# Hash-routed mixture of experts with token shift and sigmoid receptance gate

A Trainium2 kernel in raw Bass, and a series of changes to it. Each change is traced through the code, then its result is given.

Phase one walks 16 groups of 512 tokens. The scalar and vector engines blend each token with its predecessor into `mix` and split it into high and low float32r parts, the tensor engine sums three products per chunk into four `acc` banks, and the scalar engine's sigmoids go to `gates` in DRAM. Between chunks the vector engine advances the generator `routing`, which with matmuls into `rt_bank` turns token ids into expert slots and leaves row indices in `row_tok` and `row_pair`. The second phase loops over 16 experts: gpsimd gathers rows, the tensor engine runs the up and down products with a squared relu between them, and the gated result plus the input is scattered to `out`. Every engine has its own queue, and counting semaphores alone order them; phase-two buffers reuse the space of the phase-one tensors.

## The inputs

The reference program's inputs, by name, type and shape:

~~~text
x: float32 [8, 1024, 512]
itok_BxS_2_50255: int32 [8, 1024]
cond_1024: float32 [8, 512]
L0_cond_time_maa_k: float32 [512]
L0_cond_time_maa_r: float32 [512]
L0_cond_w_recept: float32 [512, 512]
L0_cond_w_key: float32 [16, 512, 1024]
L0_cond_w_value: float32 [16, 1024, 512]
~~~

## The kernel

This version passes the check below.

~~~python
import math
from contextlib import ExitStack
import concourse.bass as bass
from concourse import mybir
F32 = mybir.dt.float32
F32R = mybir.dt.float32r
BF16 = mybir.dt.bfloat16
I32 = mybir.dt.int32
ALU = mybir.AluOpType
ACT = mybir.ActivationFunctionType
AX_X = mybir.AxisListType.X
HASH_PRIME = 5099
P = 128
RAW_SLOTS = 3
H_SLOTS = 3
X_SLOTS = 3
BLOCK = 32
MIX_SLOTS = 5
WARM = 10
def moe_token_shift(nc, x, pairs, xs_t, ids, maa_k, maa_r, w_recept_t, w_key, w_value, out, gates):
    B, T = ids.shape
    E, D, F = w_key.shape
    N = B * T
    C = N // E
    J = N // P
    ST = C // P
    A = N // P
    G = N // C
    Q = P // BLOCK
    DQ = D // Q
    SB = C // BLOCK
    GB = T // C
    KD, KF = D // P, F // P
    assert E & (E - 1) == 0 and E * C == N and T & (T - 1) == 0 and T % J == 0 and T % C == 0
    assert D == 512 and F == 2 * D and ST == KD == Q == 4 and KF == 8 and G == 16
    assert DQ == KD * BLOCK
    unhash = pow(HASH_PRIME, -1, E)
    CHUNK = F
    FPC = CHUNK // D
    NCH = KD + KF // FPC
    N_CONST = 8
    PE_COUNT, PE_DROP, PE_INVERT, PE_SPREAD = 11, 21, 40, 42
    DVE_ROUTE = (6, 8, 13, 15, 17, 18, 23, 24, 25, 27, 28, 29, 31, 32, 33, 35, 36, 41, 43)
    FIRST_XK = (60, 61, 62, 63)
    FIRST_KEY = (46, 49, 52, 55)
    with ExitStack() as ctx:
        def sb(name, shape, dt):
            return ctx.enter_context(nc.sbuf_tensor(name, shape, dt))
        def psum(name):
            return ctx.enter_context(nc.psum_tensor(name, [P, 512], F32))
        def sem(name):
            return ctx.enter_context(nc.semaphore(name))
        ident = sb("ident", [P, P], F32)
        maar = sb("maar", [P, KD], F32)
        keep_r = sb("keep_r", [P, KD], F32)
        warm = sb("warm", [P, 512], BF16)
        maak = sb("maak", [P, KD], F32)
        sigmoid_table = sb("sigmoid_table", [P, 1], F32)
        mask = sb("mask", [P, A], F32)
        row_tok = sb("row_tok", [P, A], I32)
        row_pair = sb("row_pair", [P, E * SB], I32)
        raw = sb("raw", [P, RAW_SLOTS, CHUNK], F32)
        gate = sb("gate", [P, ST, D], F32)
        phase1_words = []
        with ExitStack() as phase1:
            def p1(name, shape, dt=F32):
                phase1_words.append(math.prod(shape[1:]))
                return phase1.enter_context(nc.sbuf_tensor(name, shape, dt))
            xT = p1("xT", [P, X_SLOTS, KD, 1 + C])
            wr_raw = p1("wr_raw", [P, KD, D])
            wr_hi = p1("wr_hi", [P, KD, D], F32R)
            wr_lo = p1("wr_lo", [P, KD, D], F32R)
            mix = p1("mix", [P, MIX_SLOTS, C])
            xr_hi = p1("xr_hi", [P, 2, KD, C], F32R)
            xr_lo = p1("xr_lo", [P, 2, KD, C], F32R)
        pair_odd = sb("pair_odd", [P, SB, 2 * DQ], F32)
        wv_hi = sb("wv_hi", [P, KF, D], F32R)
        wv_lo = sb("wv_lo", [P, KF, D], F32R)
        hid = sb("hid", [P, H_SLOTS, C], F32)
        h_hi = sb("h_hi", [P, KF, C], F32R)
        h_lo = sb("h_lo", [P, KF, C], F32R)
        sb("phase1_rest", [P, sum(phase1_words) - 4 * KF * C - H_SLOTS * C - SB * 2 * DQ], F32)
        with ExitStack() as routing:
            def rt(name, shape, dt=F32):
                return routing.enter_context(nc.sbuf_tensor(name, shape, dt))
            residue = rt("residue", [P, E], I32)
            residue_b = rt("residue_b", [P, E], BF16)
            segment = rt("segment", [P, E, J], BF16)
            onehot = rt("onehot", [P, E, J], BF16)
            cum = rt("cum", [P, E, J])
            prod = rt("prod", [P, E, J])
            tri = rt("tri", [P, P], BF16)
            ones = rt("ones", [P, P], BF16)
            totals = rt("totals", [P, E], BF16)
            drop_total = rt("drop_total", [P, 1], BF16)
            index_b = rt("index_b", [P, P, J], BF16)
            index_j = rt("index_j", [P, J], BF16)
            oh_b = rt("oh_b", [P, P, J], BF16)
            oh_a = rt("oh_a", [P, A, J], BF16)
            oh_aw = rt("oh_aw", [P, 2, A, J], BF16)
            b_b = rt("b_b", [P, J], BF16)
            a_b = rt("a_b", [P, J], BF16)
            wide = {name: rt(name, [P, J], dt) for name, dt in (
                ("id_i", I32), ("id_low", I32), ("id_low_b", BF16), ("e_i", I32), ("e_f", F32),
                ("slot_keep", F32), ("within", F32), ("keep", F32), ("drop", F32), ("drop_cum", F32),
                ("drop_rank", F32), ("slot_drop", F32), ("slot_diff", F32), ("slot_i", I32),
                ("b_i", I32), ("a_i", I32), ("ones_j", F32))}
            slot_base = rt("slot_base", [P, E])
            off = rt("off", [P, E])
            filled = rt("filled", [P, E])
            empty = rt("empty", [P, E])
            empty_incl = rt("empty_incl", [P, E])
            empty_excl = rt("empty_excl", [P, E])
            lane = rt("lane", [P, 1])
            slot_pos = rt("slot_pos", [P, ST])
            select = rt("select", [P, Q, Q, BLOCK])
            lane_i = rt("lane_i", [P, 1], I32)
            quarter_i = rt("quarter_i", [P, 1], I32)
            quarter = rt("quarter", [P, 1])
            tok_j = rt("tok_j", [P, A])
            tok_f = rt("tok_f", [P, A])
        id_i = wide["id_i"][:, :]
        wk_hi = sb("wk_hi", [P, KD, F], F32R)
        wk_lo = sb("wk_lo", [P, KD, F], F32R)
        xrow = sb("xrow", [P, ST, D], F32)
        pair_even = sb("pair_even", [P, SB, 2 * DQ], F32)
        prev_t = sb("prev_t", [P, 2, C], F32)
        cur_t = sb("cur_t", [P, 2, C], F32)
        xk_hi = sb("xk_hi", [P, KD, C], F32R)
        xk_lo = sb("xk_lo", [P, KD, C], F32R)
        pair = [pair_even, pair_odd]
        acc = [psum(f"acc{i}") for i in range(4)]
        rt_bank = psum("rt_bank")
        count_ps = rt_bank[:, 0:2 * E]
        drop_ps = rt_bank[:, 2 * E:2 * E + 1]
        inv_ps = rt_bank[:, P:P + 2 * A]
        tok_ps = rt_bank[:, 2 * P:2 * P + Q * A]
        s_ids = sem("s_ids")
        s_maar = sem("s_maar")
        s_warm = sem("s_warm")
        s_keep = sem("s_keep")
        s_maak = sem("s_maak")
        s_wrec = [sem(f"s_wrec{k}") for k in range(KD)]
        s_raw = [sem(f"s_raw{i}") for i in range(RAW_SLOTS)]
        s_x = [[sem(f"s_x{b}{k}") for k in range(KD)] for b in range(X_SLOTS)]
        s_store = [sem(f"s_store{t}") for t in range(ST)]
        s_cur = [sem(f"s_cur{t}") for t in range(ST)]
        s_pair = [sem(f"s_pair{b}") for b in range(2)]
        s_gat = [sem(f"s_gat{t}") for t in range(ST)]
        s_scat = [sem(f"s_scat{t}") for t in range(ST)]
        s_zero = sem("s_zero")
        s_ident = sem("s_ident")
        s_table = sem("s_table")
        s_const = sem("s_const")
        s_index = sem("s_index")
        s_route = sem("s_route")
        s_totals = sem("s_totals")
        s_drops = sem("s_drops")
        s_count = sem("s_count")
        s_oh = sem("s_oh")
        s_inv = sem("s_inv")
        s_tok = sem("s_tok")
        s_spread = sem("s_spread")
        s_rows = sem("s_rows")
        s_wrhi = sem("s_wrhi")
        s_wrlo = sem("s_wrlo")
        s_base = sem("s_base")
        s_mix = sem("s_mix")
        s_rhi = sem("s_rhi")
        s_rlo = sem("s_rlo")
        s_R = sem("s_R")
        s_sig = sem("s_sig")
        s_whi = sem("s_whi")
        s_wlo = sem("s_wlo")
        s_block = sem("s_block")
        s_xdiff = sem("s_xdiff")
        s_xk = sem("s_xk")
        s_xhi = sem("s_xhi")
        s_xlo = sem("s_xlo")
        s_U = sem("s_U")
        s_relu = sem("s_relu")
        s_sq = sem("s_sq")
        s_hhi = sem("s_hhi")
        s_hlo = sem("s_hlo")
        s_D = sem("s_D")
        s_y = sem("s_y")
        s_res = sem("s_res")
        block = ctx.enter_context(nc.Block())
        @block.sync
        def _(sp):
            def load_group(g, k):
                if g >= X_SLOTS:
                    sp.wait_ge(s_mix, KD * (g - X_SLOTS) + k + 1)
                first = g * C + g // GB
                sp.dma_start(xT[:, g % X_SLOTS, k, :],
                             xs_t[k * P:(k + 1) * P, first:first + 1 + C]).then_inc(
                                 s_x[g % X_SLOTS][k], 16)
            def store_gates(g):
                for t in range(ST):
                    sp.wait_ge(s_sig, g * ST + t + 1)
                    sp.dma_start(gates[g * C + t * P:g * C + (t + 1) * P, :],
                                 gate[:, t, :]).then_inc(s_store[t], 16)
            key = w_key.rearrange("e (k p) f -> e k p f", p=P)
            value = w_value.rearrange("e (c i p) d -> e c p i d", p=P, i=FPC)
            def load_weight(n):
                e, c = divmod(n, NCH)
                if n >= RAW_SLOTS:
                    sp.wait_ge(s_wlo, n - RAW_SLOTS + 1)
                slot = raw[:, n % RAW_SLOTS, :]
                if c < KD:
                    sp.dma_start(slot, key[e, c]).then_inc(s_raw[n % RAW_SLOTS], 16)
                else:
                    sp.dma_start(slot.rearrange("p (i d) -> p i d", i=FPC),
                                 value[e, c - KD]).then_inc(s_raw[n % RAW_SLOTS], 16)
            for k in range(KD):
                load_group(0, k)
                if k > 0:
                    sp.dma_start(wr_raw[:, k, :], w_recept_t[k * P:(k + 1) * P, :]).then_inc(s_wrec[k], 16)
            for k in range(KD):
                load_group(1, k)
            sp.dma_start(id_i, ids.rearrange("b (q j) -> (b q) j", j=J)).then_inc(s_ids, 16)
            sp.dma_start(maak[:, :], maa_k[:, :]).then_inc(s_maak, 16)
            for n in range(RAW_SLOTS):
                load_weight(n)
            for k in range(KD):
                load_group(2, k)
            for g in range(G):
                if g + X_SLOTS < G:
                    for k in range(KD):
                        load_group(g + X_SLOTS, k)
                for c in range(KD):
                    if FIRST_KEY[c] // KD == g:
                        load_weight(RAW_SLOTS + c)
                store_gates(g)
            for n in range(RAW_SLOTS + KD, E * NCH):
                load_weight(n)
        @block.gpsimd
        def _(pool):
            small_ints = {"allow_small_or_imprecise_dtypes": True}
            pool.memset(warm[:, :], 0.0).then_inc(s_warm, 1)
            pool.memset(ident[:, :], 0.0).then_inc(s_zero, 1)
            pool.wait_ge(s_zero, 1)
            pool.affine_select(out=ident[:, :], in_=ident[:, :], compare_op=ALU.not_equal, fill=1.0,
                               base=0, pattern=[[-1, P]], channel_multiplier=1).then_inc(s_ident, 1)
            pool.iota(residue[:, :], [[unhash, E]], base=0, channel_multiplier=0).then_inc(s_table, 1)
            pool.wait_ge(s_maar, 16)
            pool.tensor_scalar(keep_r[:, :], maar[:, :], -1.0, 1.0, ALU.mult, ALU.add).then_inc(s_keep, 1)
            pool.memset(segment[:, :, :], 1.0).then_inc(s_zero, 1)
            pool.wait_ge(s_zero, 2)
            pool.memset(segment[:, :, 0:1], 0.0).then_inc(s_table, 1)
            pool.memset(tri[:, :], 1.0).then_inc(s_zero, 1)
            pool.memset(ones[:, :], 1.0).then_inc(s_const, 1)
            pool.wait_ge(s_zero, 3)
            pool.affine_select(out=tri[:, :], in_=tri[:, :], compare_op=ALU.is_gt, fill=0.0,
                               base=0, pattern=[[1, P]], channel_multiplier=-1).then_inc(s_const, 1)
            pool.iota(slot_base[:, :], [[C, E]], base=-1, channel_multiplier=0,
                      **small_ints).then_inc(s_const, 1)
            pool.memset(wide["ones_j"][:, :], 1.0).then_inc(s_const, 1)
            pool.iota(lane[:, :], [[0, 1]], base=0, channel_multiplier=1,
                      **small_ints).then_inc(s_const, 1)
            pool.iota(lane_i[:, :], [[0, 1]], base=0, channel_multiplier=1).then_inc(s_const, 1)
            pool.iota(slot_pos[:, :], [[P, ST]], base=0, channel_multiplier=1,
                      **small_ints).then_inc(s_const, 1)
            pool.iota(index_j[:, :], [[1, J]], base=0, channel_multiplier=0,
                      **small_ints).then_inc(s_const, 1)
            pool.iota(index_b[:, :, :], [[1, P], [0, J]], base=0, channel_multiplier=0,
                      **small_ints).then_inc(s_index, 1)
            def gather(table, e, t, rows, dst, s):
                a = e * ST + t
                pool.indirect_dma_start(dst, None, table,
                                        bass.IndirectOffsetOnAxis(rows[:, a:a + 1], 0)).then_inc(s, 16)
            def gather_cur(e, t):
                if e > 0:
                    pool.wait_ge(s_scat[t], 16 * e)
                gather(x, e, t, row_tok, xrow[:, t, :], s_cur[t])
            def gather_gate(e, t):
                if e > 0:
                    pool.wait_ge(s_res, (e - 1) * ST + t + 1)
                gather(gates, e, t, row_tok, gate[:, t, :], s_gat[t])
            def gather_pairs(e):
                if e >= 2:
                    pool.wait_ge(s_block, 2 * KD * (e - 1))
                for i in range(SB):
                    a = e * SB + i
                    pool.indirect_dma_start(pair[e % 2][:, i, :], None, pairs,
                                            bass.IndirectOffsetOnAxis(row_pair[:, a:a + 1], 0)).then_inc(
                                                s_pair[e % 2], 16)
            def scatter(e, t):
                a = e * ST + t
                pool.wait_ge(s_res, e * ST + t + 1)
                pool.indirect_dma_start(out, bass.IndirectOffsetOnAxis(row_tok[:, a:a + 1], 0),
                                        xrow[:, t, :], None).then_inc(s_scat[t], 16)
            pool.wait_ge(s_rows, 1)
            gather_pairs(0)
            for t in range(ST):
                gather_cur(0, t)
            pool.wait_ge(s_mix, G * KD)
            gather_pairs(1)
            for t in range(ST):
                pool.wait_ge(s_store[t], 16 * G)
            for t in range(ST):
                gather_gate(0, t)
            for e in range(E):
                if e + 2 < E:
                    gather_pairs(e + 2)
                for t in range(ST):
                    scatter(e, t)
                    if e + 1 < E:
                        gather_gate(e + 1, t)
                        if t > 0:
                            gather_cur(e + 1, t - 1)
                if e + 1 < E:
                    gather_cur(e + 1, ST - 1)
            for t in range(ST):
                pool.wait_ge(s_scat[t], 16 * E)
        def weight_dst(n, key, value):
            c = n % NCH
            return key[:, c, :] if c < KD else value[:, (c - KD) * FPC:(c - KD + 1) * FPC, :].rearrange(
                "p i d -> p (i d)")
        @block.scalar
        def _(act):
            def base_xr(n):
                g, k = divmod(n, KD)
                act.wait_ge(s_x[g % X_SLOTS][k], 16 * (g // X_SLOTS + 1))
                if g == 0:
                    act.wait_ge(s_keep, 1)
                if n >= MIX_SLOTS:
                    act.wait_ge(s_rlo, n - MIX_SLOTS + 1)
                act.activation(mix[:, n % MIX_SLOTS, :], xT[:, g % X_SLOTS, k, 1:1 + C], ACT.Copy,
                               scale=keep_r[:, k:k + 1]).then_inc(s_base, 1)
            def split_xr(g, k):
                n = g * KD + k
                act.wait_ge(s_mix, n + 1)
                if g >= 2:
                    act.wait_ge(s_R, ST * (g - 1))
                act.copy(xr_hi[:, g % 2, k, :], mix[:, n % MIX_SLOTS, :]).then_inc(s_rhi, 1)
            def sigmoids(g):
                for t in range(ST):
                    act.wait_ge(s_R, g * ST + t + 1)
                    if g > 0:
                        act.wait_ge(s_store[t], 16 * g)
                    act.activation(gate[:, t, :], acc[t][:, :], ACT.Sigmoid).then_inc(s_sig, 1)
            def split_weight(n):
                e, c = divmod(n, NCH)
                act.wait_ge(s_raw[n % RAW_SLOTS], 16 * (n // RAW_SLOTS + 1))
                if n == 0:
                    act.wait_ge(s_rows, 1)
                if e > 0 and c == 0:
                    act.wait_ge(s_U, KF * e)
                if e > 0 and c == KD:
                    act.wait_ge(s_D, ST * e)
                act.copy(weight_dst(n, wk_hi, wv_hi), raw[:, n % RAW_SLOTS, :]).then_inc(s_whi, 1)
            def split_xk(e, k):
                act.wait_ge(s_xk, e * KD + k + 1)
                if e > 0:
                    act.wait_ge(s_U, KF * e)
                act.copy(xk_hi[:, k, :], prev_t[:, k % 2, :]).then_inc(s_xhi, 1)
            def relu(n):
                act.wait_ge(s_U, n + 1)
                if n >= H_SLOTS:
                    act.wait_ge(s_hlo, n - H_SLOTS + 1)
                act.activation(hid[:, n % H_SLOTS, :], acc[n % 4][:, :], ACT.Relu).then_inc(s_relu, 1)
            def split_hidden(n):
                act.wait_ge(s_sq, n + 1)
                act.copy(h_hi[:, n % KF, :], hid[:, n % H_SLOTS, :]).then_inc(s_hhi, 1)
            def split_w_recept(k):
                act.wait_ge(s_wrec[k], 16)
                act.copy(wr_hi[:, k, :], wr_raw[:, k, :]).then_inc(s_wrhi, 1)
            act.dma_start(wr_raw[:, 0, :], w_recept_t[0:P, :]).then_inc(s_wrec[0], 16)
            act.dma_start(maar[:, :], maa_r[:, :]).then_inc(s_maar, 16)
            act.wait_ge(s_ident, 1)
            act.activation(sigmoid_table[:, :], ident[:, 0:1], ACT.Sigmoid)
            for k in range(KD):
                base_xr(k)
                split_w_recept(k)
                split_xr(0, k)
            base_xr(KD)
            for g in range(G):
                for k in range(KD):
                    if g + 1 < G:
                        if (g + 1) * KD + k + 1 < G * KD:
                            base_xr((g + 1) * KD + k + 1)
                        split_xr(g + 1, k)
                    if g * KD + k in FIRST_KEY:
                        split_weight(FIRST_KEY.index(g * KD + k))
                    if g * KD + k == FIRST_XK[0]:
                        split_xk(0, 0)
                        split_xk(0, 1)
                    elif g * KD + k in FIRST_XK[1:3]:
                        split_xk(0, 1 + FIRST_XK.index(g * KD + k))
                    if k == min(g, KD - 1):
                        sigmoids(g)
            for e in range(E):
                for m in range(KF):
                    n = e * KF + m
                    relu(n)
                    if m > 0:
                        split_hidden(n - 1)
                    if m < NCH - KD:
                        split_weight(e * NCH + KD + m)
                split_hidden(n)
                if e + 1 < E:
                    w = (e + 1) * NCH
                    for k in range(KD):
                        split_weight(w + k)
                        split_xk(e + 1, k)
        @block.vector
        def _(dve):
            steps = [0]
            v = {name: t[:, :] for name, t in wide.items()}
            def step(ins, read_next=True):
                steps[0] += 1
                ins.then_inc(s_route, 1)
                if read_next:
                    dve.wait_ge(s_route, steps[0])
            def over_j(w):
                return w[:, :].unsqueeze(2).to_broadcast([P, w.shape[1], J])
            def over(w, n):
                return w.unsqueeze(1).to_broadcast([P, n, w.shape[1]])
            def by_slots(w):
                return w[:, :, :].rearrange("p e j -> p j e")
            def routing():
                dve.wait_ge(s_table, 1)
                step(dve.tensor_scalar(residue[:, :], residue[:, :], E - 1, None, ALU.bitwise_and))
                step(dve.tensor_copy(residue_b[:, :], residue[:, :]), False)
                dve.wait_ge(s_ids, 16)
                step(dve.tensor_scalar(v["id_low"], v["id_i"], E - 1, None, ALU.bitwise_and))
                step(dve.tensor_copy(v["id_low_b"], v["id_low"]))
                step(dve.tensor_tensor(onehot[:, :, :], over(v["id_low_b"], E), over_j(residue_b),
                                       ALU.is_equal))
                yield
                dve.wait_ge(s_table, 2)
                dve.wait_ge(s_const, N_CONST)
                step(dve.tensor_tensor_scan(cum[:, :, :].rearrange("p e j -> p (e j)"),
                                            segment[:, :, :].rearrange("p e j -> p (e j)"),
                                            onehot[:, :, :].rearrange("p e j -> p (e j)"), 0.0,
                                            ALU.mult, ALU.add))
                dve.tensor_copy(totals[:, :], cum[:, :, J - 1]).then_inc(s_totals, 1)
                step(dve.tensor_scalar(v["e_i"], v["id_low"], HASH_PRIME % E, None, ALU.mult))
                step(dve.tensor_scalar(v["e_i"], v["e_i"], E - 1, None, ALU.bitwise_and))
                step(dve.tensor_copy(v["e_f"], v["e_i"]), False)
                yield
                dve.wait_ge(s_count, 1)
                step(dve.tensor_tensor(off[:, :], count_ps[:, 0:E], slot_base[:, :], ALU.add), False)
                step(dve.tensor_scalar(filled[:, :], count_ps[:, E:2 * E], float(C), None, ALU.min))
                step(dve.tensor_tensor(cum[:, :, :], cum[:, :, :], over_j(off), ALU.add), False)
                step(dve.tensor_scalar(empty[:, :], filled[:, :], -1.0, float(C), ALU.mult, ALU.add))
                yield
                step(dve.tensor_tensor(prod[:, :, :], cum[:, :, :], onehot[:, :, :], ALU.mult), False)
                step(dve.tensor_tensor_scan(empty_incl[:, :], v["ones_j"][:, 0:E], empty[:, :], 0.0,
                                            ALU.mult, ALU.add))
                yield
                step(dve.tensor_reduce(v["slot_keep"], by_slots(prod), AX_X, ALU.add), False)
                step(dve.tensor_tensor(empty_excl[:, :], empty_incl[:, :], empty[:, :], ALU.subtract))
                yield
                step(dve.scalar_tensor_tensor(v["within"], v["e_f"], -float(C), v["slot_keep"],
                                              ALU.mult, ALU.add))
                step(dve.tensor_scalar(v["drop"], v["within"], float(C), None, ALU.is_ge))
                step(dve.tensor_tensor_scan(v["drop_cum"], v["ones_j"], v["drop"], 0.0, ALU.mult,
                                            ALU.add))
                dve.tensor_copy(drop_total[:, :], v["drop_cum"][:, J - 1:J]).then_inc(s_drops, 1)
                step(dve.tensor_scalar(v["keep"], v["within"], float(C), None, ALU.is_lt), False)
                yield
                dve.wait_ge(s_count, 2)
                step(dve.tensor_scalar(v["drop_rank"], v["drop_cum"], drop_ps[:, 0:1], -1.0,
                                       ALU.add, ALU.add))
                step(dve.tensor_tensor(prod[:, :, :], over(v["drop_rank"], E), over_j(empty_excl),
                                       ALU.is_ge))
                yield
                step(dve.tensor_tensor(prod[:, :, :], prod[:, :, :], over_j(filled), ALU.mult))
                yield
                step(dve.tensor_reduce(v["slot_drop"], by_slots(prod), AX_X, ALU.add))
                yield
                step(dve.tensor_tensor(v["slot_drop"], v["slot_drop"], v["drop_rank"], ALU.add))
                step(dve.tensor_tensor(v["slot_diff"], v["slot_keep"], v["slot_drop"], ALU.subtract))
                step(dve.tensor_tensor(v["slot_diff"], v["slot_diff"], v["keep"], ALU.mult))
                step(dve.tensor_tensor(v["slot_i"], v["slot_diff"], v["slot_drop"], ALU.add))
                step(dve.tensor_scalar(v["a_i"], v["slot_i"], P.bit_length() - 1, None,
                                       ALU.logical_shift_right), False)
                step(dve.tensor_scalar(v["b_i"], v["slot_i"], P - 1, None, ALU.bitwise_and))
                step(dve.tensor_copy(a_b[:, :], v["a_i"]), False)
                step(dve.tensor_copy(b_b[:, :], v["b_i"]))
                yield
                dve.wait_ge(s_index, 1)
                for q in range(4):
                    js = slice(q * J // 4, (q + 1) * J // 4)
                    step(dve.tensor_tensor(oh_b[:, :, js], over(b_b[:, js], P), index_b[:, :, js],
                                           ALU.is_equal), q == 3)
                    yield
                step(dve.tensor_tensor(oh_a[:, :, :], over(a_b[:, :], A), index_b[:, 0:A, :],
                                       ALU.is_equal))
                yield
                step(dve.tensor_scalar(oh_aw[:, 0, :, :], oh_a[:, :, :], lane[:, 0:1], None,
                                       ALU.mult), False)
                yield
                dve.tensor_tensor(oh_aw[:, 1, :, :], oh_a[:, :, :], over(index_j[:, :], A),
                                  ALU.mult).then_inc(s_oh, 1)
                step(dve.tensor_tensor(mask[:, :].rearrange("p (e t) -> p e t", t=ST),
                                       slot_pos[:, :].unsqueeze(1).to_broadcast([P, E, ST]),
                                       filled[:, :].unsqueeze(2).to_broadcast([P, E, ST]), ALU.is_lt),
                     False)
                yield
                dve.wait_ge(s_ident, 1)
                step(dve.tensor_copy(select[:, :, :, :],
                                     ident[:, :].rearrange("p (b r) -> p b r", b=Q).unsqueeze(2)
                                     .to_broadcast([P, Q, Q, BLOCK])), False)
                dve.wait_ge(s_inv, 1)
                step(dve.tensor_copy(tok_j[:, :], inv_ps[:, A:2 * A]))
                dve.scalar_tensor_tensor(tok_f[:, :], inv_ps[:, 0:A], float(J), tok_j[:, :],
                                         ALU.mult, ALU.add).then_inc(s_tok, 1)
                dve.wait_ge(s_tok, 1)
                step(dve.tensor_copy(row_tok[:, :], tok_f[:, :]))
                step(dve.tensor_scalar(quarter_i[:, :], lane_i[:, :], BLOCK.bit_length() - 1, None,
                                       ALU.logical_shift_right))
                step(dve.tensor_copy(quarter[:, :], quarter_i[:, :]))
                yield
                dve.wait_ge(s_spread, 1)
                dve.tensor_scalar(row_pair[:, :].rearrange("p (a b) -> p b a", b=Q),
                                  tok_ps[:, :].rearrange("p (b a) -> p b a", b=Q), float(Q),
                                  quarter[:, 0:1], ALU.mult, ALU.add).then_inc(s_rows, 1)
                yield
            def mix_xr(g, k):
                n = g * KD + k
                slot = mix[:, n % MIX_SLOTS, :]
                dve.wait_ge(s_base, n + 1)
                dve.scalar_tensor_tensor(slot, xT[:, g % X_SLOTS, k, 0:C], maar[:, k:k + 1], slot,
                                         ALU.mult, ALU.add).then_inc(s_mix, 1)
            def split_xr(n):
                g, k = divmod(n, KD)
                dve.wait_ge(s_rhi, n + 1)
                dve.tensor_tensor(xr_lo[:, g % 2, k, :], mix[:, n % MIX_SLOTS, :],
                                  xr_hi[:, g % 2, k, :].bitcast(F32), ALU.subtract).then_inc(s_rlo, 1)
            def split_weight(n):
                dve.wait_ge(s_whi, n + 1)
                dve.tensor_tensor(weight_dst(n, wk_lo, wv_lo), raw[:, n % RAW_SLOTS, :],
                                  weight_dst(n, wk_hi, wv_hi).bitcast(F32), ALU.subtract).then_inc(s_wlo, 1)
            def mix_xk(e, c):
                n = e * KD + c
                prev, cur = prev_t[:, c % 2, :], cur_t[:, c % 2, :]
                if c == 0:
                    dve.wait_ge(s_pair[e % 2], 16 * SB * (e // 2 + 1))
                if n >= 2:
                    dve.wait_ge(s_xlo, n - 1)
                for half, dst in enumerate((prev, cur)):
                    first = half * DQ + c * BLOCK
                    dve.transpose(dst.rearrange("p (s r) -> p s r", r=BLOCK),
                                  pair[e % 2][:, :, first:first + BLOCK]).then_inc(s_block, 1)
                dve.wait_ge(s_block, 2 * n + 2)
                dve.tensor_tensor(prev, prev, cur, ALU.subtract).then_inc(s_xdiff, 1)
                dve.wait_ge(s_xdiff, n + 1)
                dve.scalar_tensor_tensor(prev, prev, maak[:, c:c + 1], cur,
                                         ALU.mult, ALU.add).then_inc(s_xk, 1)
            def split_xk(e, k):
                dve.wait_ge(s_xhi, e * KD + k + 1)
                dve.tensor_tensor(xk_lo[:, k, :], prev_t[:, k % 2, :], xk_hi[:, k, :].bitcast(F32),
                                  ALU.subtract).then_inc(s_xlo, 1)
            def square(n):
                dve.wait_ge(s_relu, n + 1)
                h = hid[:, n % H_SLOTS, :]
                dve.tensor_tensor(h, h, h, ALU.mult).then_inc(s_sq, 1)
            def split_hidden(n):
                dve.wait_ge(s_hhi, n + 1)
                dve.tensor_tensor(h_lo[:, n % KF, :], hid[:, n % H_SLOTS, :],
                                  h_hi[:, n % KF, :].bitcast(F32), ALU.subtract).then_inc(s_hlo, 1)
            def result(e, t):
                n = e * ST + t
                dve.wait_ge(s_D, n + 1)
                dve.wait_ge(s_gat[t], 16 * (e + 1))
                dve.wait_ge(s_cur[t], 16 * (e + 1))
                dve.scalar_tensor_tensor(gate[:, t, :], acc[t][:, :], mask[:, n:n + 1], gate[:, t, :],
                                         ALU.mult, ALU.mult).then_inc(s_y, 1)
                dve.wait_ge(s_y, n + 1)
                dve.tensor_tensor(xrow[:, t, :], gate[:, t, :], xrow[:, t, :], ALU.add).then_inc(s_res, 1)
            route = routing()
            dve.wait_ge(s_maar, 16)
            mixed = 0
            for r in range(-KD, G * KD):
                n = r + KD
                while mixed < min(G * KD, n + (1 if n < KD else 2)):
                    mix_xr(*divmod(mixed, KD))
                    mixed += 1
                if r < 0:
                    dve.wait_ge(s_wrhi, n + 1)
                    dve.tensor_tensor(wr_lo[:, n, :], wr_raw[:, n, :], wr_hi[:, n, :].bitcast(F32),
                                      ALU.subtract).then_inc(s_wrlo, 1)
                if n < G * KD:
                    split_xr(n)
                if r in FIRST_KEY:
                    split_weight(FIRST_KEY.index(r))
                if r in DVE_ROUTE:
                    next(route)
                if r == FIRST_XK[0]:
                    dve.wait_ge(s_maak, 16)
                    mix_xk(0, 0)
                    mix_xk(0, 1)
                elif r == FIRST_XK[1]:
                    split_xk(0, 0)
                    mix_xk(0, 2)
                elif r == FIRST_XK[2]:
                    split_xk(0, 1)
                    mix_xk(0, 3)
                elif r == FIRST_XK[3]:
                    split_xk(0, 2)
                    split_xk(0, 3)
            for e in range(E):
                for m in range(KF):
                    n = e * KF + m
                    square(n)
                    if m > 0:
                        split_hidden(n - 1)
                    if m < NCH - KD:
                        split_weight(e * NCH + KD + m)
                    elif m in (4, 6) and e + 1 < E:
                        mix_xk(e + 1, (m - 4) // 2)
                split_hidden(n)
                if e + 1 == E:
                    for t in range(ST):
                        result(e, t)
                    continue
                w = (e + 1) * NCH
                split_weight(w)
                split_xk(e + 1, 0)
                mix_xk(e + 1, 2)
                result(e, 0)
                split_weight(w + 1)
                split_xk(e + 1, 1)
                mix_xk(e + 1, 3)
                result(e, 1)
                split_weight(w + 2)
                split_xk(e + 1, 2)
                result(e, 2)
                split_weight(w + 3)
                split_xk(e + 1, 3)
                result(e, 3)
        @block.tensor
        def _(pe):
            def triple(bank, hi, lo, m_hi, m_lo, first, last):
                pe.matmul(bank[:, :], hi, m_hi, start=first, stop=False)
                pe.matmul(bank[:, :], hi, m_lo, start=False, stop=False)
                return pe.matmul(bank[:, :], lo, m_hi, start=False, stop=last)
            def warm_up():
                pe.wait_ge(s_warm, 1)
                for i in range(WARM):
                    pe.matmul(acc[0][:, :], warm[:, 0:P], warm[:, :], start=True, stop=True)
            def first_receptance():
                pe.wait_ge(s_rhi, 1)
                pe.wait_ge(s_wrhi, 1)
                for t in range(ST):
                    pe.matmul(acc[t][:, :], xr_hi[:, 0, 0, t * P:(t + 1) * P], wr_hi[:, 0, :],
                              start=True, stop=False)
                pe.wait_ge(s_wrlo, 1)
                for t in range(ST):
                    pe.matmul(acc[t][:, :], xr_hi[:, 0, 0, t * P:(t + 1) * P], wr_lo[:, 0, :],
                              start=False, stop=False)
                pe.wait_ge(s_rlo, 1)
                for t in range(ST):
                    pe.matmul(acc[t][:, :], xr_lo[:, 0, 0, t * P:(t + 1) * P], wr_hi[:, 0, :],
                              start=False, stop=False)
            def receptance(g, k):
                pe.wait_ge(s_rlo, g * KD + k + 1)
                if g == 0:
                    pe.wait_ge(s_wrlo, k + 1)
                for t in range(ST):
                    if g > 0 and k == 0:
                        pe.wait_ge(s_sig, (g - 1) * ST + t + 1)
                    rows = slice(t * P, (t + 1) * P)
                    mm = triple(acc[t], xr_hi[:, g % 2, k, rows], xr_lo[:, g % 2, k, rows],
                                wr_hi[:, k, :], wr_lo[:, k, :], k == 0, k == KD - 1)
                    if k == KD - 1:
                        mm.then_inc(s_R, 1)
            def count():
                pe.wait_ge(s_totals, 1)
                pe.matmul(count_ps[:, 0:E], tri[:, :], totals[:, :], start=True, stop=True)
                pe.matmul(count_ps[:, E:2 * E], ones[:, :], totals[:, :], start=True,
                          stop=True).then_inc(s_count, 1)
            def count_drops():
                pe.wait_ge(s_drops, 1)
                pe.matmul(drop_ps[:, 0:1], tri[:, :], drop_total[:, :], start=True,
                          stop=True).then_inc(s_count, 1)
            def invert():
                pe.wait_ge(s_oh, 1)
                for j in range(J):
                    mm = pe.matmul(inv_ps[:, 0:2 * A], oh_b[:, :, j],
                                   oh_aw[:, :, :, j].rearrange("p h a -> p (h a)"),
                                   start=(j == 0), stop=(j == J - 1))
                mm.then_inc(s_inv, 1)
            def spread():
                pe.wait_ge(s_tok, 1)
                for b in range(Q):
                    mm = pe.matmul(tok_ps[:, b * A:(b + 1) * A],
                                   select[:, b, :, :].rearrange("p q r -> p (q r)"), tok_f[:, :],
                                   start=True, stop=True)
                mm.then_inc(s_spread, 1)
            def up(e, m):
                n = e * KF + m
                if m >= 4:
                    pe.wait_ge(s_relu, n - 3)
                elif e == 0:
                    pe.wait_ge(s_sig, (G - 1) * ST + m + 1)
                else:
                    pe.wait_ge(s_y, (e - 1) * ST + m + 1)
                cols = slice(m * P, (m + 1) * P)
                for k in range(KD):
                    if m == 0:
                        pe.wait_ge(s_wlo, e * NCH + k + 1)
                        pe.wait_ge(s_xlo, e * KD + k + 1)
                    mm = triple(acc[m % 4], wk_hi[:, k, cols], wk_lo[:, k, cols], xk_hi[:, k, :],
                                xk_lo[:, k, :], k == 0, k == KD - 1)
                mm.then_inc(s_U, 1)
            def down(e, t):
                pe.wait_ge(s_relu, e * KF + 5 + t)
                rows = slice(t * P, (t + 1) * P)
                for k in range(KF):
                    if t == 0:
                        if k % FPC == 0:
                            pe.wait_ge(s_wlo, e * NCH + KD + k // FPC + 1)
                        pe.wait_ge(s_hlo, e * KF + k + 1)
                    mm = triple(acc[t], h_hi[:, k, rows], h_lo[:, k, rows], wv_hi[:, k, :], wv_lo[:, k, :],
                                k == 0, k == KF - 1)
                mm.then_inc(s_D, 1)
            warm_up()
            for g in range(G):
                for k in range(KD):
                    if g == 0 and k == 0:
                        first_receptance()
                    else:
                        receptance(g, k)
                    for part, at in ((count, PE_COUNT), (count_drops, PE_DROP),
                                     (invert, PE_INVERT), (spread, PE_SPREAD)):
                        if g * KD + k == at:
                            part()
            for e in range(E):
                for m in range(KF):
                    up(e, m)
                for t in range(ST):
                    down(e, t)
def kernel(**inputs):
    import numpy as _np
    import concourse.bacc as _bacc
    from concourse import mybir as _mybir
    from concourse.bass_utils import run_bass_kernel_spmd as _run
    x = _np.asarray(inputs["x"])
    cond = _np.asarray(inputs["cond_1024"])
    w_key = _np.asarray(inputs["L0_cond_w_key"])
    B, T, D = x.shape
    E, _, F = w_key.shape
    xs = _np.concatenate([cond[:, None, :], x], axis=1)
    q, c, r = P // BLOCK, D // P, BLOCK
    arrays = {
        "x": _np.ascontiguousarray(x).reshape(B * T, D),
        "pairs": _np.stack([xs[:, :-1].reshape(B, T, q, D // q), x.reshape(B, T, q, D // q)],
                           axis=3).reshape(B * T * q, 2 * D // q),
        "xs_t": _np.ascontiguousarray(xs.reshape(B * (T + 1), D).T),
        "token_ids": _np.ascontiguousarray(inputs["itok_BxS_2_50255"]),
        "time_maa_k": _np.ascontiguousarray(
            _np.asarray(inputs["L0_cond_time_maa_k"]).reshape(q, c, r).transpose(0, 2, 1)).reshape(P, c),
        "time_maa_r": _np.ascontiguousarray(
            _np.asarray(inputs["L0_cond_time_maa_r"]).reshape(c, P).T),
        "w_recept_t": _np.ascontiguousarray(_np.asarray(inputs["L0_cond_w_recept"]).T),
        "w_key": _np.ascontiguousarray(
            w_key.reshape(E, q, c, r, F).transpose(0, 2, 1, 3, 4)).reshape(E, D, F),
        "w_value": _np.ascontiguousarray(inputs["L0_cond_w_value"]),
    }
    nc = _bacc.Bacc("TRN2", target_bir_lowering=False, num_devices=1)
    args = [nc.dram_tensor(name, a.shape, _mybir.dt.from_np(a.dtype), kind="ExternalInput").ap()
            for name, a in arrays.items()]
    out = nc.dram_tensor("out", (B * T, D), _mybir.dt.float32, kind="ExternalOutput").ap()
    gates = nc.dram_tensor("gates", (B * T, D), _mybir.dt.float32, kind="Internal").ap()
    moe_token_shift(nc, *args, out, gates)
    r = _run(nc, [arrays], core_ids=[0])
    return r.results[0]["out"].reshape(B, T, D)
~~~

## The check

Each version is built for the chip and then run in the instruction-level simulator with its race detector on. The run must end, and the outputs must be finite and agree with the reference within bounds. A version can fail by a data race (a PSUM bank conflict among them), a semaphore race, a deadlock, NaN or inf, wrong values, a read of memory that it has not written, or a refusal by the build. The simulator fills memory that was never written with NaN and refuses most reads of bytes that still belong to an earlier tile.

## Change 1, to the kernel above

~~~diff
--- before.py
+++ after.py
@@ -572,7 +572,6 @@
                 dve.wait_ge(s_y, n + 1)
                 dve.tensor_tensor(xrow[:, t, :], gate[:, t, :], xrow[:, t, :], ALU.add).then_inc(s_res, 1)
             route = routing()
-            dve.wait_ge(s_maar, 16)
             mixed = 0
             for r in range(-KD, G * KD):
                 n = r + KD
~~~

The change removes the `dve.wait_ge(s_maar, 16)` that stood ahead of the vector engine's main loop. Two things are to be checked: whether the `s_base` wait in `mix_xr` orders its read of `maar` after the load, by way of `s_keep` and the `s_maar` wait on gpsimd, and whether no vector instruction reads `maar` ahead of its first `s_base` wait.

`maar` has one writer, `act.dma_start(maar[:, :], maa_r[:, :]).then_inc(s_maar, 16)`, and no other DMA counts on `s_maar`. On gpsimd, `pool.wait_ge(s_maar, 16)` stands before the `tensor_scalar` that fills `keep_r` and raises `s_keep` to 1. For `g == 0`, `base_xr` runs `act.wait_ge(s_keep, 1)` before the activation that raises `s_base`, and `base_xr(0)` is the first call. `mix_xr(0, 0)` waits for `s_base` at 1. The chain is therefore `s_maar` 16, `s_keep` 1, `s_base` 1, read; each link waits on a completion, so the load has landed.

On the vector engine only `mix_xr` names `maar`, in the instruction after `dve.wait_ge(s_base, n + 1)`. `route = routing()` only creates a generator; its body first runs at `next(route)` with `r` at 6, and it never names `maar`. At `r = -4`, `n` is 0 and the `while` bound is 1, so `mix_xr(0, 0)` is the first vector work. Later calls wait for larger counts, and `maar` is not written again, so every read is ordered.

Verdict: it passes the check.

Result: the version passed the check.

## Change 2, to the kernel above

~~~diff
--- before.py
+++ after.py
@@ -638,24 +638,6 @@
                 pe.matmul(bank[:, :], hi, m_hi, start=first, stop=False)
                 pe.matmul(bank[:, :], hi, m_lo, start=False, stop=False)
                 return pe.matmul(bank[:, :], lo, m_hi, start=False, stop=last)
-            def warm_up():
-                pe.wait_ge(s_warm, 1)
-                for i in range(WARM):
-                    pe.matmul(acc[0][:, :], warm[:, 0:P], warm[:, :], start=True, stop=True)
-            def first_receptance():
-                pe.wait_ge(s_rhi, 1)
-                pe.wait_ge(s_wrhi, 1)
-                for t in range(ST):
-                    pe.matmul(acc[t][:, :], xr_hi[:, 0, 0, t * P:(t + 1) * P], wr_hi[:, 0, :],
-                              start=True, stop=False)
-                pe.wait_ge(s_wrlo, 1)
-                for t in range(ST):
-                    pe.matmul(acc[t][:, :], xr_hi[:, 0, 0, t * P:(t + 1) * P], wr_lo[:, 0, :],
-                              start=False, stop=False)
-                pe.wait_ge(s_rlo, 1)
-                for t in range(ST):
-                    pe.matmul(acc[t][:, :], xr_lo[:, 0, 0, t * P:(t + 1) * P], wr_hi[:, 0, :],
-                              start=False, stop=False)
             def receptance(g, k):
                 pe.wait_ge(s_rlo, g * KD + k + 1)
                 if g == 0:
@@ -718,13 +700,9 @@
                     mm = triple(acc[t], h_hi[:, k, rows], h_lo[:, k, rows], wv_hi[:, k, :], wv_lo[:, k, :],
                                 k == 0, k == KF - 1)
                 mm.then_inc(s_D, 1)
-            warm_up()
             for g in range(G):
                 for k in range(KD):
-                    if g == 0 and k == 0:
-                        first_receptance()
-                    else:
-                        receptance(g, k)
+                    receptance(g, k)
                     for part, at in ((count, PE_COUNT), (count_drops, PE_DROP),
                                      (invert, PE_INVERT), (spread, PE_SPREAD)):
                         if g * KD + k == at:
~~~

The change deletes `warm_up` and `first_receptance`, so that `receptance` also handles the first group's first chunk. Two things are to be checked: whether the `s_rlo` and `s_wrlo` waits in `receptance` also order its reads of `xr_hi` and `wr_hi` after the scalar engine's writes, and whether the first matmul into each `acc` bank starts its sum afresh.

`receptance(0, 0)` waits for `s_rlo` at 1 and, since `g == 0`, for `s_wrlo` at 1. The vector engine raises `s_rlo` in `split_xr(0)`, behind `dve.wait_ge(s_rhi, n + 1)`, and `s_rhi` is raised by the scalar engine's copy into `xr_hi[:, 0, 0, :]`. It raises `s_wrlo` behind `dve.wait_ge(s_wrhi, n + 1)`, and `s_wrhi` is raised by the copy into `wr_hi[:, 0, :]`. Each low part is computed from its high part, so both counts at 1 mean that all four operands are written. Neither vector step waits on the tensor engine, so the first call can always proceed.

`receptance` passes `k == 0` to `triple` as `first`, and the first of its three matmuls takes `start=first`. For `t` from 0 to 3 that matmul targets `acc[t]`, a separate `[P, 512]` F32 tensor of one 2 KiB bank, so each of the four sums starts by overwriting its whole bank. The other two matmuls of the triple have `start=False` and add. `s_warm` is still raised to 1 on gpsimd with no waiter left, which blocks nobody, and `warm` is no longer read.

Verdict: it passes the check.

Result: the version passed the check.

## Change 3, on top of change 1

~~~diff
--- before.py
+++ after.py
@@ -17,7 +17,7 @@
 BLOCK = 32
 MIX_SLOTS = 5
 WARM = 10
-def moe_token_shift(nc, x, pairs, xs_t, ids, maa_k, maa_r, w_recept_t, w_key, w_value, out, gates):
+def moe_token_shift(nc, x, pairs, xs_t, ids, maa_k, w_recept_t, w_key, w_value, out, gates):
     B, T = ids.shape
     E, D, F = w_key.shape
     N = B * T
@@ -51,7 +51,6 @@
         def sem(name):
             return ctx.enter_context(nc.semaphore(name))
         ident = sb("ident", [P, P], F32)
-        maar = sb("maar", [P, KD], F32)
         keep_r = sb("keep_r", [P, KD], F32)
         warm = sb("warm", [P, 512], BF16)
         maak = sb("maak", [P, KD], F32)
@@ -67,7 +66,7 @@
                 phase1_words.append(math.prod(shape[1:]))
                 return phase1.enter_context(nc.sbuf_tensor(name, shape, dt))
             xT = p1("xT", [P, X_SLOTS, KD, 1 + C])
-            wr_raw = p1("wr_raw", [P, KD, D])
+            wr_raw = p1("wr_raw", [P, KD, D + 1])
             wr_hi = p1("wr_hi", [P, KD, D], F32R)
             wr_lo = p1("wr_lo", [P, KD, D], F32R)
             mix = p1("mix", [P, MIX_SLOTS, C])
@@ -136,7 +135,6 @@
         inv_ps = rt_bank[:, P:P + 2 * A]
         tok_ps = rt_bank[:, 2 * P:2 * P + Q * A]
         s_ids = sem("s_ids")
-        s_maar = sem("s_maar")
         s_warm = sem("s_warm")
         s_keep = sem("s_keep")
         s_maak = sem("s_maak")
@@ -243,8 +241,10 @@
             pool.affine_select(out=ident[:, :], in_=ident[:, :], compare_op=ALU.not_equal, fill=1.0,
                                base=0, pattern=[[-1, P]], channel_multiplier=1).then_inc(s_ident, 1)
             pool.iota(residue[:, :], [[unhash, E]], base=0, channel_multiplier=0).then_inc(s_table, 1)
-            pool.wait_ge(s_maar, 16)
-            pool.tensor_scalar(keep_r[:, :], maar[:, :], -1.0, 1.0, ALU.mult, ALU.add).then_inc(s_keep, 1)
+            for k in range(KD):
+                pool.wait_ge(s_wrec[k], 16)
+                pool.tensor_scalar(keep_r[:, k:k + 1], wr_raw[:, k, D:D + 1], -1.0, 1.0,
+                                   ALU.mult, ALU.add).then_inc(s_keep, 1)
             pool.memset(segment[:, :, :], 1.0).then_inc(s_zero, 1)
             pool.wait_ge(s_zero, 2)
             pool.memset(segment[:, :, 0:1], 0.0).then_inc(s_table, 1)
@@ -323,7 +323,7 @@
                 g, k = divmod(n, KD)
                 act.wait_ge(s_x[g % X_SLOTS][k], 16 * (g // X_SLOTS + 1))
                 if g == 0:
-                    act.wait_ge(s_keep, 1)
+                    act.wait_ge(s_keep, k + 1)
                 if n >= MIX_SLOTS:
                     act.wait_ge(s_rlo, n - MIX_SLOTS + 1)
                 act.activation(mix[:, n % MIX_SLOTS, :], xT[:, g % X_SLOTS, k, 1:1 + C], ACT.Copy,
@@ -365,9 +365,8 @@
                 act.copy(h_hi[:, n % KF, :], hid[:, n % H_SLOTS, :]).then_inc(s_hhi, 1)
             def split_w_recept(k):
                 act.wait_ge(s_wrec[k], 16)
-                act.copy(wr_hi[:, k, :], wr_raw[:, k, :]).then_inc(s_wrhi, 1)
+                act.copy(wr_hi[:, k, :], wr_raw[:, k, 0:D]).then_inc(s_wrhi, 1)
             act.dma_start(wr_raw[:, 0, :], w_recept_t[0:P, :]).then_inc(s_wrec[0], 16)
-            act.dma_start(maar[:, :], maa_r[:, :]).then_inc(s_maar, 16)
             act.wait_ge(s_ident, 1)
             act.activation(sigmoid_table[:, :], ident[:, 0:1], ACT.Sigmoid)
             for k in range(KD):
@@ -523,7 +522,7 @@
                 n = g * KD + k
                 slot = mix[:, n % MIX_SLOTS, :]
                 dve.wait_ge(s_base, n + 1)
-                dve.scalar_tensor_tensor(slot, xT[:, g % X_SLOTS, k, 0:C], maar[:, k:k + 1], slot,
+                dve.scalar_tensor_tensor(slot, xT[:, g % X_SLOTS, k, 0:C], wr_raw[:, k, D:D + 1], slot,
                                          ALU.mult, ALU.add).then_inc(s_mix, 1)
             def split_xr(n):
                 g, k = divmod(n, KD)
@@ -580,7 +579,7 @@
                     mixed += 1
                 if r < 0:
                     dve.wait_ge(s_wrhi, n + 1)
-                    dve.tensor_tensor(wr_lo[:, n, :], wr_raw[:, n, :], wr_hi[:, n, :].bitcast(F32),
+                    dve.tensor_tensor(wr_lo[:, n, :], wr_raw[:, n, 0:D], wr_hi[:, n, :].bitcast(F32),
                                       ALU.subtract).then_inc(s_wrlo, 1)
                 if n < G * KD:
                     split_xr(n)
@@ -753,9 +752,8 @@
         "token_ids": _np.ascontiguousarray(inputs["itok_BxS_2_50255"]),
         "time_maa_k": _np.ascontiguousarray(
             _np.asarray(inputs["L0_cond_time_maa_k"]).reshape(q, c, r).transpose(0, 2, 1)).reshape(P, c),
-        "time_maa_r": _np.ascontiguousarray(
-            _np.asarray(inputs["L0_cond_time_maa_r"]).reshape(c, P).T),
-        "w_recept_t": _np.ascontiguousarray(_np.asarray(inputs["L0_cond_w_recept"]).T),
+        "w_recept_t": _np.concatenate([_np.asarray(inputs["L0_cond_w_recept"]).T,
+                                       _np.asarray(inputs["L0_cond_time_maa_r"])[:, None]], axis=1),
         "w_key": _np.ascontiguousarray(
             w_key.reshape(E, q, c, r, F).transpose(0, 2, 1, 3, 4)).reshape(E, D, F),
         "w_value": _np.ascontiguousarray(inputs["L0_cond_w_value"]),
~~~

The change drops `maar` and `s_maar` and carries `maa_r` as an extra column of `wr_raw`, with `s_keep` counted per chunk. Two things are to be checked: whether `phase1_rest` keeps `residue` and the other routing buffers clear of `xr_lo` with `wr_raw` widened, and whether column `D` of `wr_raw` has landed and stays intact for every `mix_xr` that reads it.

The phase-one tensors now total 23056 words, 92224 bytes per partition, because `wr_raw` holds 4·513 words. `phase1_rest` fills the reused space to exactly that sum: 23056 − 22016 = 1040 words, so `residue` starts 92224 bytes above `xT`. An SBUF allocation starts on a multiple of 32 bytes per partition, and `phase1_words` does not count the gaps that this leaves. With the gap behind it, `xT` takes 24640 bytes instead of 24624 and `wr_raw` 8224 instead of 8208, so `xr_lo` ends at 92256. The phase-two sizes are all multiples of 32 and add no padding. `residue[:, 0:8]` therefore lies on `xr_lo[:, 1, 3, 504:512]`.

Column `D` itself is sound. It arrives in the DMA counted by `s_wrec[k]`, which reaches `mix_xr` through `s_keep` and `s_base`; `wv_hi` and `wv_lo` overwrite it only after the scalar engine has seen `s_mix` at 64.

The gpsimd iota fills `residue` ahead of the `keep_r` instructions. At `r = 3` the vector engine's `split_xr(7)` writes `xr_lo[:, 1, 3, :]` over it, and at `r = 6` the first `next(route)` reads `residue` for its `bitwise_and`. Those bytes belong to `xr_lo`; on a chip the table would be corrupt too.

Verdict: it reads memory that it has not written, or goes out of bounds.

Result: the version read memory that it had not written, or went out of bounds.

~~~text
RuntimeError: Attempt to read data for sbuf tensor residue (id: 30) accessed memory that's potentially conflicting with
  - xr_lo (line 67, 
~~~

## Change 4, to the kernel above

~~~diff
--- before.py
+++ after.py
@@ -214,8 +214,9 @@
                                  value[e, c - KD]).then_inc(s_raw[n % RAW_SLOTS], 16)
             for k in range(KD):
                 load_group(0, k)
-                if k > 0:
-                    sp.dma_start(wr_raw[:, k, :], w_recept_t[k * P:(k + 1) * P, :]).then_inc(s_wrec[k], 16)
+                if k == 0:
+                    sp.dma_start(maar[:, :], maa_r[:, :]).then_inc(s_maar, 16)
+                sp.dma_start(wr_raw[:, k, :], w_recept_t[k * P:(k + 1) * P, :]).then_inc(s_wrec[k], 16)
             for k in range(KD):
                 load_group(1, k)
             sp.dma_start(id_i, ids.rearrange("b (q j) -> (b q) j", j=J)).then_inc(s_ids, 16)
@@ -237,7 +238,6 @@
         @block.gpsimd
         def _(pool):
             small_ints = {"allow_small_or_imprecise_dtypes": True}
-            pool.memset(warm[:, :], 0.0).then_inc(s_warm, 1)
             pool.memset(ident[:, :], 0.0).then_inc(s_zero, 1)
             pool.wait_ge(s_zero, 1)
             pool.affine_select(out=ident[:, :], in_=ident[:, :], compare_op=ALU.not_equal, fill=1.0,
~~~

The change adds loads of `maar` and `wr_raw[:, 0, :]` to the sync queue and removes the gpsimd memset of `warm` with its `s_warm` increment. Two things are to be checked: whether `s_warm` reaches the 1 that `warm_up` waits for, and whether a count of 16 on `s_wrec[0]` and on `s_maar` means that every load into its buffer has landed.

The only increment of `s_warm` was on the deleted `pool.memset(warm[:, :], 0.0)`. `warm_up` still opens with `pe.wait_ge(s_warm, 1)`, so the tensor queue stops before its first matmul, `s_R` stays 0 and `sigmoids(0)` never runs. That is a deadlock, but it shows only when all other work has come to rest.

The scalar queue still issues its own loads of `wr_raw[:, 0, :]` and `maar`. Each buffer now has two loads on two queues, each semaphore collects 32, and no wait stands before any of the four. The Trainium skill, "DMA: Bandwidth & Descriptors", orders two DMAs only by waiting for the first one's full count before issuing the second. Eight engines finishing both `maar` loads already make 16, so `pool.wait_ge(s_maar, 16)` can pass with the other engines' partitions not landed.

The two writes of `maar` are thus unordered, a write-after-write race. `maar` is the second DMA on both queues, while sync's `wr_raw[:, 0, :]` is its third, so the `maar` pair meets first, at startup, before the stalled tensor queue matters.

Verdict: it fails with a data race.

Result: the version failed with a data race.

~~~text
RaceCondition: Single-core race (core 0)
WRITE(maar) without proper synchronization with prior op WRITE(maar) that updates s_maar to 16, but this WRITE only waited on s_maar >= 0. Both are SDMA packets (numbered per (queue, engine) ring, over the whole run, in the order their producers registered them): prior is packets on HWDGE queue of SP (qSPDynamicHW) engines 0,1,2,3,4,5,6,7,8,9,10,11,12,13,14,15 (#1 on engine 0); current is packets on HWDGE queue of Activation (qActDynamicHW) engines 0,1,2,3,4,5,6,7,8,9,10,11,12,13,14,15 (#1 on engine 0): different DMA queues, and nothing but a waited semaphore orders packets across queues. Reme [cut]
[cut]
~~~
